# A change to a kernel

A Trainium2 kernel in raw Bass. Each change is traced through the code before it is run; then its result is given, and at the end why.

## The inputs

From the reference program:

~~~python
kernel_name = 'mk_adaln_d1_jaxref_r8_dbde34'
_drawn_inputs = setup_inputs
def setup_inputs(seed: int=0):
    np.random.seed(seed)
    _w = jnp.asarray
    def _L0_attn_setup():
        import jax, jax.numpy as jnp
        import numpy as np
        D_MODEL = 128
        NUM_HEADS = 16
        D_K = D_MODEL // NUM_HEADS
        ROPE_THETA = 10000.0
        def _apply_rope(t):
            S, dk = (t.shape[-2], t.shape[-1])
            inv_freq = 1.0 / ROPE_THETA ** (jnp.arange(0, dk, 2) / dk)
            angles = jnp.outer(jnp.arange(S), inv_freq)
            cos = jnp.repeat(jnp.cos(angles), 2, axis=-1).astype(t.dtype)
            sin = jnp.repeat(jnp.sin(angles), 2, axis=-1).astype(t.dtype)
            t_even = t[..., 0::2]
            t_odd = t[..., 1::2]
            t_rot = jnp.stack([-t_odd, t_even], axis=-1).reshape(t.shape)
            return t * cos + t_rot * sin
        key = jax.random.key(seed)
        kx, kq, kk, kv, ko = jax.random.split(key, 5)
        B, S = (4, 256)
        std = (2.0 / (D_MODEL + D_MODEL)) ** 0.5
        def w(k):
            return jax.random.truncated_normal(k, -3.0, 3.0, (D_MODEL, D_MODEL), jnp.float32) * std
        return {'x': jax.random.normal(kx, (B, S, D_MODEL), jnp.float32), 'Wq': w(kq), 'Wk': w(kk), 'Wv': w(kv), 'Wo': w(ko)}
    _L0_attn_in = _L0_attn_setup()
    def _L0_ffn_setup():
        import jax, jax.numpy as jnp
        import numpy as np
        B, S, D, T = (4, 512, 128, 8)
        key = jax.random.key(seed)
        k1, k2, k3, k4 = jax.random.split(key, 4)
        x = jax.random.normal(k1, (B, S, D), dtype=jnp.float32)
        tile_sigs = jax.random.normal(k2, (T, D), dtype=jnp.float32)
        bound = 1.0 / np.sqrt(D)
        W = jax.random.uniform(k3, (T, D, D), minval=-bound, maxval=bound, dtype=jnp.float32)
        b = jax.random.uniform(k4, (T, D), minval=-bound, maxval=bound, dtype=jnp.float32)
        return {'x': x, 'tile_sigs': tile_sigs, 'W': W, 'b': b}
    _L0_ffn_in = _L0_ffn_setup()
    _L0_c = _w((lambda *s: np.random.randn(*s).astype(np.float32) * 0.05)(2, 128))
    _L0_wmod = _w((lambda *s: np.random.randn(*s).astype(np.float32) * 0.05)(128, 6 * 128) * 128 ** (-0.5))
    _d = {'L0_attn_x': _L0_attn_in['x'], 'L0_attn_Wq': _L0_attn_in['Wq'], 'L0_attn_Wk': _L0_attn_in['Wk'], 'L0_attn_Wv': _L0_attn_in['Wv'], 'L0_attn_Wo': _L0_attn_in['Wo'], 'L0_ffn_tile_sigs': _L0_ffn_in['tile_sigs'], 'L0_ffn_W': _L0_ffn_in['W'], 'L0_ffn_b': _L0_ffn_in['b'], 'L0_c': _L0_c, 'L0_wmod': _L0_wmod}
    _x0 = _d['L0_attn_x']
    _d['L0_attn_x'] = jax.random.normal(jax.random.fold_in(jax.random.key(seed), 1), (2, 1024, 128), dtype=_x0.dtype)
    del _x0
    return _d
def setup_inputs(seed=0):
    import zlib
    import numpy as np
    out = dict(_drawn_inputs(seed))
    spreads = {}
    factors = {'L0_ffn_b': 4.694}
    for name, (base, spread) in spreads.items():
        noise = np.random.default_rng([zlib.crc32(name.encode()), seed]).standard_normal(out[name].shape)
        drawn = base * np.exp(spread * noise) if base else spread * noise
        out[name] = jnp.asarray(drawn.astype(out[name].dtype))
    for name, factor in factors.items():
        out[name] = (out[name] * factor).astype(out[name].dtype)
    return out
~~~

## The kernel

This version passes the check below. Parts that the changes do not touch are left out, as marked.

~~~python
from contextlib import ExitStack
import numpy as np
import concourse.bass as bass
from concourse import mybir
F32 = mybir.dt.float32
BF16 = mybir.dt.bfloat16
ALU = mybir.AluOpType
ACT = mybir.ActivationFunctionType
AX_X = mybir.AxisListType.X
P = 128
BATCH, SEQ, D = 2, 1024, 128
HEADS = 16
DK = D // HEADS
EXPERTS = 8
TILES = SEQ // P
CHUNK = 512
CT = CHUNK // P
GH = 4
GROUPS = BATCH * HEADS // GH
GPB = HEADS // GH
SCALE = float(DK) ** -0.5
EPS = 1e-5
COMBOS = 6
Q_PART = [0, 0, 0, 1, 1, 2]
K_PART = [0, 1, 2, 0, 1, 0]
SROWS = COMBOS * DK
ZROWS = 96
MROW = ZROWS
VW = 32
NEG = -1.0e30
def max_items():
    hi = [("diag", h, (i,)) for i in (4, 6) for h in (0, 1)]
    hi += [("wide", h, (6, 4)) for h in (0, 1)] + [("wide", h, (7, 5)) for h in (0, 1)]
    hi += [("two", h, (5, 4, 7, 4)) for h in (0, 1)]
    hi += [("full", h, (i, pr)) for i in range(4, 8) for pr in (0, 1) for h in (0, 1)]
    lo = [("diag", h, (i,)) for i in (0, 2) for h in (0, 1)]
    lo += [("wide", h, (2, 0)) for h in (0, 1)] + [("wide", h, (3, 1)) for h in (0, 1)]
    lo += [("two", h, (1, 0, 3, 0)) for h in (0, 1)]
    return hi, lo
HI, LO = max_items()
ITEMS = HI + LO
NI, NHI = len(ITEMS), len(HI)
STEPS = [(1, j) for j in range(8)] + [(0, j) for j in range(4)]
NS = len(STEPS)
PRING = 3
SHARE = [5, 5, 4, 4, 4, 2, 1, 1, 4, 3, 2, 1]
assert sum(SHARE) == NI and NS % PRING == 0
def held_by(engine, always, count, *waits):
    counts = [(s, n if isinstance(n, int) else engine.to_reg(n)) for s, n in waits]
    engine.wait_ge(always, count)
    for s, n in counts:
        engine.wait_ge(s, n)
def rope_tables():
    inv = (1.0 / np.float32(10000.0) ** (np.arange(0, DK, 2, dtype=np.float32) / np.float32(DK))).astype(np.float32)
    ang = np.outer(np.arange(SEQ, dtype=np.float32), inv).astype(np.float32)
    cos = np.repeat(np.cos(ang), 2, axis=-1)
    sin = np.repeat(np.sin(ang), 2, axis=-1)
    sin[:, 0::2] *= -1.0
    both = np.stack([cos, sin]).astype(np.float32).reshape(2, TILES, P, DK)
    return np.ascontiguousarray(both.transpose(2, 0, 1, 3))
def adaln_block_kernel(nc, x, wq, wk, wv, wo, sigs, w_ffn, b_ffn, cond, wmod, rope, out):
    x_t = x.rearrange("b (t p) d -> p (b t) d", p=P)
    out_t = out.rearrange("b (t p) d -> p (b t) d", p=P)
    parts_dram = nc.dram_tensor("parts_dram", (2, GROUPS * GH, COMBOS, DK, SEQ), BF16).ap()
    with ExitStack() as ctx:
        def sb(name, shape, dt=F32):
            return ctx.enter_context(nc.sbuf_tensor(name, shape, dt))
        def psum(name, shape):
            return ctx.enter_context(nc.psum_tensor(name, shape, F32))
        def sem(name):
            return ctx.enter_context(nc.semaphore(name))
        st = psum("st", [P, 4, CHUNK])
        ring = psum("ring", [P, 2, CHUNK])
        pv = psum("pv", [P, CHUNK])
        misc = psum("misc", [P, CHUNK])
        misc_bf = misc[:, 0:64].bitcast(BF16)
        ident = sb("ident", [P, P])
        ident_bf = sb("ident_bf", [P, P], BF16)
        causal = sb("causal", [P, P])
        ones = sb("ones", [P, P])
        mhalf = sb("mhalf", [P, CT])
        prio = sb("prio", [P, EXPERTS])
        rope_sb = sb("rope_sb", [P, 2, TILES, DK])
        x_sb = sb("x_sb", [P, BATCH * TILES, D])
        wqkv = sb("wqkv", [P, 3 * D])
        wo_sb = sb("wo_sb", [P, D])
        wmod_sb = sb("wmod_sb", [P, 6 * D])
        wffn = sb("wffn", [P, EXPERTS, D])
        brow = sb("brow", [P, CT, D])
        small = sb("small", [P, D])
        cond_t = sb("cond_t", [P, BATCH])
        cond_e = sb("cond_e", [P, BATCH])
        cond_1 = sb("cond_1", [P, BATCH])
        cond_r = sb("cond_r", [P, BATCH])
        silu_t = sb("silu_t", [P, BATCH])
        silu_bc = sb("silu_bc", [P, BATCH, P])
# ... lines 97 to 122 left out
        vg = [sb(f"vg{i}", [P, TILES, GH, VW]) for i in range(2)]
        prob = [sb(f"prob{i}", [P, GH, CHUNK]) for i in range(PRING)]
        junk = [sb(f"junk{i}", [P, P], BF16) for i in range(8)]
        pmax = sb("pmax", [P, 2, GH, CT, 4])
# ... lines 127 to 164 left out
        rmax_ready, msplit, mparts_ready = sem("rmax_ready"), sem("msplit"), sem("mparts_ready")
        mtp_full, mt_ready = sem("mtp_full"), sem("mt_ready")
        st_full, p_ready, masked, pv_done, vg_ready = sem("st_full"), sem("p_ready"), sem("masked"), sem("pv_done"), sem("vg_ready")
        u_ready, ut_full, rden_done, att_ready = sem("u_ready"), sem("ut_full"), sem("rden_done"), sem("att_ready")
        at_full, at_ready, wo_full, x2_ready = sem("at_full"), sem("at_ready"), sem("wo_full"), sem("x2_ready")
        stats2, aggr2, var2, rstd2, xh2_ready = sem("stats2"), sem("aggr2"), sem("var2"), sem("rstd2"), sem("xh2_ready")
# ... lines 171 to 177 left out
        def _(sp):
            for c in range(4):
                sp.dma_start(x_sb[:, CT * c:CT * c + CT, :], x_t[:, CT * c:CT * c + CT, :]).then_inc(x_in[c], 16)
            def store_parts(c):
                b = c // 2
                for ten in range(2):
                    sp.wait_ge(part3, 2 * c + ten + 1)
                    for combo in range(COMBOS):
                        part = (Q_PART, K_PART)[ten][combo]
                        sp.dma_start(
                            parts_dram[ten, HEADS * b:HEADS * b + HEADS, combo, :, CHUNK * (c % 2):CHUNK * (c % 2) + CHUNK],
                            parts[:, c % 2, ten, part, :]).then_inc(parts_out[c], 16)
            def load_stacks(a, par, hl):
                lo = CHUNK * hl
                for ten, stack in ((0, qs[par]), (1, ks[par])):
                    src = parts_dram[ten, bass.ds(GH * (2 * a + par), GH), :, :, lo:lo + CHUNK]
                    sp.dma_start(stack[0:SROWS, :, lo:lo + CHUNK], src.rearrange("h c d t -> (c d) h t")).then_inc(kq_in[par][hl], 16)
            def load_maxima(a, par, hl):
                sp.wait_ge(mt_ready, 2 * (2 * a + par) + (1 if hl else 2))
                for slot in range(GH):
                    dst = qs[par][MROW:MROW + 3, slot, CHUNK * hl:CHUNK * hl + CHUNK]
                    sp.dma_start(dst.rearrange("p (i q) -> p i q", i=CT),
                                 mt[par][hl][12 * slot:12 * slot + 12, :]).then_inc(m_in[par][hl], 16)
# ... lines 201 to 210 left out
            load_maxima(0, 0, 1)
            def group(a, par, loads, more):
                u = 2 * a + par
                load_maxima(a, par, 0)
                if loads:
                    held_by(sp, x_in[0], 16, (st_full, 2 * NS * u + 16))
                    load_stacks(a + 1, par, 1)
                if more:
                    load_maxima(a + par, 1 - par, 1)
                if loads:
                    held_by(sp, x_in[0], 16, (st_full, 2 * NS * (u + 1)))
                    load_stacks(a + 1, par, 0)
            group(0, 0, True, True)
# ... lines 224 to 235 left out
        def _(pe):
# ... lines 237 to 240 left out
            def modulation():
                pe.wait_ge(dve_c, 8)
                pe.wait_ge(wmod_in, 16)
                for n, j in enumerate((0, 1, 3, 4)):
                    last = pe.matmul(ring[:, 0, 16 + 2 * n:18 + 2 * n], wmod_sb[:, D * j:D * j + D], silu_t[:], start=True, stop=True)
                last.then_inc(mod_full, 1)
                for b in range(BATCH):
                    for n, j in enumerate((2, 5)):
                        last = pe.matmul(ring[:, 1, D * (2 * b + n):D * (2 * b + n + 1)], silu_bc[:, b, :],
                                         wmod_sb[:, D * j:D * j + D], start=True, stop=True)
                last.then_inc(gate_full, 1)
            def x_transposes(c):
                pe.wait_ge(xh_ready, c + 1)
                pe.wait_ge(ht_ready, c)
                for t in range(CT):
                    last = pe.transpose(misc[:, P * t:P * t + P], xh[:, t, :], ident[:])
                last.then_inc(xt_full, 1)
# ... lines 258 to 267 left out
                        last.then_inc(qk_full, 1)
                pe.wait_ge(v_read, c)
                for t in range(CT):
                    last = pe.matmul(pv[:, P * t:P * t + P], ht[:, P * t:P * t + P], wqkv[:, 2 * D:3 * D], start=True, stop=True)
                last.then_inc(v_full, 1)
            def qk_transposes(c):
                pe.wait_ge(roped_ready, 2 * (c + 1))
                if c == 0:
                    pe.wait_ge(gate_raw_ready, 1)
                for ten in range(2):
                    pe.wait_ge(res1, 2 * (c - 1) + ten + 1) if c else None
                    for t in range(CT):
                        last = pe.transpose(ring[:, ten, P * t:P * t + P], roped[:, t, D * ten:D * ten + D], ident[:])
                    last.then_inc(qkt_full, 1)
            modulation()
            x_transposes(0)
            projections(0)
            for c in range(4):
                if c < 3:
                    x_transposes(c + 1)
                    projections(c + 1)
                qk_transposes(c)
            def max_item(a, par, n):
                kind, half, what = ITEMS[n]
                q, k = qs[par], ks[par]
                if n == 0:
                    pe.wait_ge(kq_in[par][1], 32 * (a + 1))
                if n == NHI - 16:
                    pe.wait_ge(kq_in[par][0], 32 * (a + 1))
                pe.wait_ge(s_free, NI * (2 * a + par) + n + 1)
                bank = ring[:, n % 2, :]
                def mm(col, pair, i, j, w):
                    return pe.matmul(bank[:, col:col + P * w], q[0:ZROWS, 2 * pair + half, P * i:P * i + P],
                                     k[0:ZROWS, 2 * pair + half, P * j:P * (j + w)], start=True, stop=True)
                for pair in range(2):
                    if kind == "diag":
                        for m in range(2):
                            last = mm(P * (2 * m + pair), pair, what[0] + m, what[0] + m, 1)
                    elif kind == "wide":
                        last = mm(2 * P * pair, pair, what[0], what[1], 2)
                    elif kind == "two":
                        for m in range(2):
                            last = mm(P * (2 * m + pair), pair, what[2 * m], what[2 * m + 1], 1)
                    elif what[1] == pair:
                        last = mm(0, pair, what[0], 0, 4)
                last.then_inc(s_full, 1)
            def max_transpose(a, par, hl):
                u = 2 * a + par
                waits = [(mparts_ready, 2 * u + (1 if hl else 2))]
                if not hl:
                    waits.append((mt_ready, 2 * u + 1))
                elif not (isinstance(a, int) and u == 0):
                    waits.append((att_ready, 2 * u - 1))
                held_by(pe, const_done, 1, *waits)
                pe.transpose(misc_bf[0:GH * 3 * CT, :], msp[hl][:].rearrange("p s k i -> p (s k i)"), ident_bf[:]).then_inc(mtp_full, 1)
            def score_unit(a, par, k, pair):
                c, j = STEPS[k]
                u = 2 * a + par
                unit = 2 * k + pair
                if k == 0 and pair == 0:
                    pe.wait_ge(m_in[par][1], 64 * (a + 1))
                if k == 8 and pair == 0:
                    pe.wait_ge(m_in[par][0], 64 * (a + 1))
                pe.wait_ge(p_ready, 2 * NS * u + unit + 1)
                off = max(0, P * j - CHUNK * c)
                for half in range(2):
                    slot = 2 * pair + half
                    last = pe.matmul(st[:, 2 * (unit % 2) + half, off:CHUNK], ks[par][:, slot, P * j:P * j + P],
                                     qs[par][:, slot, CHUNK * c + off:CHUNK * (c + 1)], start=True, stop=True)
                last.then_inc(st_full, 1)
            def weighted_sum(a, par, k):
                c, j = STEPS[k]
                u = 2 * a + par
                off = max(0, P * j - CHUNK * c)
                if k == 0:
                    pe.wait_ge(vg_ready, u + 1)
                if j == 0:
                    pe.wait_ge(u_ready, 2 * u + (1 - c))
                if P * j >= CHUNK * c:
                    pe.wait_ge(masked, 8 * u + (k - 4) + 1)
                pe.wait_ge(p_ready, 2 * NS * u + 2 * k + 2 + 2)
                for s in range(GH):
                    last = pe.matmul(pv[VW * s:VW * s + VW, off:CHUNK], vg[par][:, j, s, :], prob[k % PRING][:, s, off:CHUNK],
                                     start=(j == 0), stop=(j == (7 if c else 3)))
                last.then_inc(pv_done, 1)
            def sum_transposes(u, c):
                pe.wait_ge(u_ready, 2 * u + (2 - c))
                for t in range(CT):
                    last = pe.transpose(misc[:, P * t:P * t + P], uo[c][:, P * t:P * t + P], ident[:])
                last.then_inc(ut_full, 1)
            def group(a, par, first, more):
                u = 2 * a + par
                na, npar = a + par, 1 - par
                n = 0
                for k in range(NS):
                    score_unit(a, par, k, 0)
                    share = SHARE[k] if more else 0
                    for i in range(share // 2):
                        max_item(na, npar, n)
                        n += 1
                    score_unit(a, par, k, 1)
                    if k >= 1:
                        weighted_sum(a, par, k - 1)
                    for i in range(share - share // 2):
                        max_item(na, npar, n)
                        n += 1
                    if k == 1:
                        max_transpose(a, par, 0)
                    if k == 2 and not first:
                        pe.wait_ge(mt_ready, 2 * u + 2)
                        sum_transposes(u - 1, 0)
                    if k == 9:
                        if first:
                            pe.wait_ge(mt_ready, 2 * u + 2)
                        else:
                            pe.wait_ge(att_ready, 2 * u)
                        sum_transposes(u, 1)
                    if k == 10 and more:
                        max_transpose(na, npar, 1)
                weighted_sum(a, par, NS - 1)
            pe.sem_inc(pv_done, PRING)
            pe.wait_ge(part3, 8)
            pe.wait_ge(res1, 8)
            pe.wait_ge(rot_ready, 8)
            pe.wait_ge(v_read, 4)
            for n in range(NI):
                max_item(0, 0, n)
            max_transpose(0, 0, 1)
            group(0, 0, True, True)
            with pe.Fori(0, 3) as it:
                group(it, 1, False, True)
                group(it + 1, 0, False, True)
            group(3, 1, False, False)
            pe.wait_ge(att_ready, 15)
            sum_transposes(7, 0)
            for e in range(4):
                b, cc = e // 2, e % 2
                pe.wait_ge(att_ready, 16)
                pe.wait_ge(h2t_ready, e)
                pe.wait_ge(oh_ready, e)
                for t in range(CT):
                    last = pe.transpose(st[:, 0, P * t:P * t + P],
                                        att[:, CT * cc + t, GPB * b:GPB * b + GPB, :].rearrange("p g e -> p (g e)"), ident[:])
                last.then_inc(at_full, 1)
                pe.wait_ge(at_ready, e + 1)
                pe.wait_ge(gates_ready, 1)
                for t in range(CT):
                    last = pe.matmul(st[:, 1, P * t:P * t + P], att_t[:, P * t:P * t + P], wo_g[:, b, :], start=True, stop=True)
                last.then_inc(wo_full, 1)
                pe.wait_ge(xh2_ready, e + 1)
                for t in range(CT):
                    last = pe.transpose(st[:, 2, P * t:P * t + P], xh[:, t, :], ident[:])
                last.then_inc(xt2_full, 1)
                pe.wait_ge(h2t_ready, e + 1)
                for t in range(CT):
                    last = pe.matmul(st[:, 3, EXPERTS * t:EXPERTS * (t + 1)], h2t[:, P * t:P * t + P], sign_t[:], start=True, stop=True)
                last.then_inc(sc_full, 1)
                def experts(t, hf):
                    n = 8 * e + 2 * t + hf
                    pe.wait_ge(y_used, n + 1)
                    pe.matmul(ring[:, n % 2, :], h2t[:, P * t:P * t + P],
                              wffn_g[:, b, 4 * hf:4 * hf + 4, :].rearrange("p t e -> p (t e)"), start=True, stop=True).then_inc(y_full, 1)
                experts(0, 0)
                experts(0, 1)
                pe.wait_ge(oh_ready, e + 1)
                pe.transpose(misc[:, 0:P], onehot[:].rearrange("p t e -> p (t e)"), ident[:]).then_inc(oht_full, 1)
                pe.wait_ge(oht_ready, e + 1)
                pe.matmul(pv[:], onehot_t[:], bias_g[:, b, :, :].rearrange("p t e -> p (t e)"), start=True, stop=True).then_inc(bias_full, 1)
                for t in range(1, CT):
                    experts(t, 0)
                    experts(t, 1)
        @block.scalar
        def _(act):
            act.dma_start(small[0:BATCH, :], cond).then_inc(small_in, 16)
            act.dma_start(small[32:32 + EXPERTS, :], sigs).then_inc(small_in, 16)
            act.dma_start(wmod_sb[:], wmod).then_inc(wmod_in, 16)
            for n, w in enumerate((wq, wk, wv)):
                act.dma_start(wqkv[:, D * n:D * n + D], w).then_inc(wqkv_in, 16)
            act.dma_start(rope_sb[:], rope).then_inc(rope_in, 16)
            act.dma_start(wo_sb[:], wo).then_inc(late_in, 16)
            act.dma_start(wffn[:], w_ffn.rearrange("t d e -> d t e")).then_inc(late_in, 16)
            act.wait_ge(const_done, 2)
            for t in range(CT):
# ... lines 451 to 454 left out
            def normed(c):
                b = c // 2
                act.wait_ge(xt_full, c + 1)
                if c:
                    act.wait_ge(v_full, c)
                nc.scalar.activation(ht[:], misc[:], ACT.Identity, bias=mod_t[:, 0, b:b + 1], scale=mod_t[:, 1, b:b + 1]).then_inc(ht_ready, 1)
            def copy_v(c):
                b = c // 2
                act.wait_ge(v_full, c + 1)
                nc.scalar.copy(v_tok[:, GPB * b:GPB * b + GPB, CT * (c % 2):CT * (c % 2) + CT, :].rearrange("p g t e -> p t g e"),
                               pv[:].rearrange("p (t g e) -> p t g e", t=CT, g=GPB)).then_inc(v_read, 1)
            def split(c):
                for ten in range(2):
                    act.wait_ge(qkt_full, 2 * c + ten + 1)
                    if c >= 2:
                        act.wait_ge(parts_out[c - 2], 16 * COMBOS * 2)
                    nc.scalar.copy(parts[:, c % 2, ten, 0, :], ring[:, ten, :]).then_inc(part1, 1)
                for ten in range(2):
                    act.wait_ge(res1, 2 * c + ten + 1)
                    nc.scalar.copy(parts[:, c % 2, ten, 1, :], resid[:, ten, :]).then_inc(part2, 1)
            normed(0)
            copy_v(0)
            for c in range(4):
                if c < 3:
                    normed(c + 1)
                    copy_v(c + 1)
                split(c)
            def copy_max(a, par, hl):
                u = 2 * a + par
                act.wait_ge(mtp_full, 2 * u + (1 if hl else 2))
                act.wait_ge(m_in[par][hl], 64 * a)
                nc.scalar.copy(mt[par][hl][:], misc_bf[0:GH * 3 * CT, :]).then_inc(mt_ready, 1)
            def probabilities(a, par, k):
                c, j = STEPS[k]
                u = 2 * a + par
                off = max(0, P * j - CHUNK * c)
                for pair in range(2):
                    unit = 2 * k + pair
                    if pair == 0:
                        act.wait_ge(pv_done, NS * u + k + 1)
                    act.wait_ge(st_full, 2 * NS * u + unit + 1)
                    b0 = 2 * (unit % 2)
                    nc.scalar.activation(prob[k % PRING][:, 2 * pair:2 * pair + 2, off:CHUNK], st[:, b0:b0 + 2, off:CHUNK],
                                         ACT.Exp, scale=SCALE).then_inc(p_ready, 1)
            def copy_sums(u, c, first):
                act.wait_ge(pv_done, PRING + NS * u + (8 if c else 12))
                if not first:
                    act.wait_ge(ut_full, 2 * u - (1 if c else 0))
                nc.scalar.copy(uo[c][:], pv[:]).then_inc(u_ready, 1)
            def group(a, par, first, more):
                u = 2 * a + par
                for k in range(NS):
                    probabilities(a, par, k)
                    if k == 0 and not first:
                        copy_sums(u - 1, 0, False)
                    if k == 1:
                        copy_max(a, par, 0)
                    if k == 8:
                        copy_sums(u, 1, first)
                    if k == 10 and more:
                        copy_max(a + par, 1 - par, 1)
            act.sem_inc(p_ready, 2)
            copy_max(0, 0, 1)
            group(0, 0, True, True)
            with act.Fori(0, 3) as it:
                group(it, 1, False, True)
                group(it + 1, 0, False, True)
            group(3, 1, False, False)
            copy_sums(7, 0, False)
            for e in range(4):
                b = e // 2
                act.wait_ge(at_full, e + 1)
                if e:
                    act.wait_ge(wo_full, e)
                nc.scalar.copy(att_t[:], st[:, 0, :]).then_inc(at_ready, 1)
                act.wait_ge(xt2_full, e + 1)
                if e:
                    act.wait_ge(y_full, 8 * e)
                nc.scalar.activation(h2t[:], st[:, 2, :], ACT.Identity, bias=mod_t[:, 2, b:b + 1], scale=mod_t[:, 3, b:b + 1]).then_inc(h2t_ready, 1)
                act.wait_ge(oht_full, e + 1)
                if e:
                    act.wait_ge(bias_full, e)
                nc.scalar.copy(onehot_t[:], misc[:, 0:P]).then_inc(oht_ready, 1)
        @block.vector
        def _(dve):
            dve.wait_ge(small_full, 1)
            nc.vector.tensor_copy(cond_t[:], ring[:, 0, 0:BATCH]).then_inc(dve_c, 1)
            nc.vector.tensor_scalar(sig_neg[:], st[:, 0, 0:EXPERTS], 0.0, None, ALU.is_lt).then_inc(dve_c, 1)
            dve.wait_ge(dve_c, 2)
            nc.vector.scalar_tensor_tensor(out=sign_t[:], in0=st[:, 0, 0:EXPERTS], scalar=0.0, in1=sig_neg[:],
                                           op0=ALU.is_gt, op1=ALU.subtract).then_inc(dve_c, 1)
            dve.wait_ge(exp_c, 1)
            nc.vector.tensor_scalar(cond_1[:], cond_e[:], 1.0, None, ALU.add).then_inc(dve_c, 1)
            dve.wait_ge(dve_c, 4)
            nc.vector.reciprocal(cond_r[:], cond_1[:]).then_inc(dve_c, 1)
            dve.wait_ge(dve_c, 5)
            nc.vector.tensor_tensor(silu_t[:], cond_t[:], cond_r[:], ALU.mult).then_inc(dve_c, 1)
            dve.wait_ge(dve_c, 6)
            for b in range(BATCH):
                nc.vector.tensor_scalar(silu_bc[:, b, :], ones[:], silu_t[:, b:b + 1], None, ALU.mult).then_inc(dve_c, 1)
            def norm(n, src, stat_s, aggr_s, var_s, rstd_s, out_s):
                for t in range(CT):
                    nc.vector.bn_stats(stats[:, t, :], src[:, t, :]).then_inc(stat_s, 1)
                dve.wait_ge(stat_s, CT * (n + 1))
                for t in range(CT):
                    nc.vector.bn_aggr(mv[:, t, :], stats[:, t, :]).then_inc(aggr_s, 1)
                dve.wait_ge(aggr_s, CT * (n + 1))
                nc.vector.tensor_scalar(var_eps[:], mv[:, :, 1], EPS, None, ALU.add).then_inc(var_s, 1)
                dve.wait_ge(rstd_s, n + 1)
                for t in range(CT):
                    last = nc.vector.tensor_scalar(xh[:, t, :], src[:, t, :], mv[:, t, 0:1], rstd[:, t:t + 1], ALU.subtract, ALU.mult)
                last.then_inc(out_s, 1)
            def front_norm(c):
                dve.wait_ge(x_in[c], 16)
                if c:
                    dve.wait_ge(xt_full, c)
                norm(c, x_sb[:, CT * c:CT * c + CT, :], stats_done, aggr_done, var_ready, rstd_ready, xh_ready)
# ... lines 572 to 588 left out
            def split(c):
                for ten in range(2):
                    dve.wait_ge(part1, 2 * c + ten + 1)
                    if c:
                        dve.wait_ge(part3, 2 * (c - 1) + ten + 1)
                    nc.vector.tensor_tensor(resid[:, ten, :], ring[:, ten, :], parts[:, c % 2, ten, 0, :], ALU.subtract).then_inc(res1, 1)
                for ten in range(2):
                    dve.wait_ge(part2, 2 * c + ten + 1)
                    nc.vector.tensor_tensor(parts[:, c % 2, ten, 2, :], resid[:, ten, :], parts[:, c % 2, ten, 1, :], ALU.subtract).then_inc(part3, 1)
            front_norm(0)
            dve.wait_ge(mod_full, 1)
            for n in range(4):
                last = nc.vector.tensor_scalar(mod_t[:, n, :], ring[:, 0, 16 + 2 * n:18 + 2 * n], float(n % 2), None, ALU.add)
            last.then_inc(mod_ready, 1)
            dve.wait_ge(gate_full, 1)
# ... lines 604 to 607 left out
            for c in range(4):
# ... lines 609 to 612 left out
                split(c)
            def max_item(a, par, n):
                kind, half, what = ITEMS[n]
                v = 2 * a + par
                if kind == "diag":
                    held_by(dve, const_done, 2, (s_full, NI * v + n + 1), (s_free, NI * v + n + 1))
                else:
                    dve.wait_ge(s_full, NI * v + n + 1)
                bank = ring[:, n % 2, :]
                hl = 1 if n < NHI else 0
                t0 = CT * hl
                def to(i, pair, part):
                    return pmax[:, hl, 2 * pair + half, i - t0, part:part + 1]
                if kind == "diag":
                    for m in range(2):
                        for pair in range(2):
                            blk = 2 * m + pair
                            last = nc.vector.tensor_tensor_reduce(
                                out=junk[4 * (n % 2) + blk][:], in0=bank[:, P * blk:P * blk + P], in1=causal[:], scale=1.0,
                                scalar=-3.0e38, op0=ALU.add, op1=ALU.max, accum_out=to(what[0] + m, pair, 0))
                elif kind == "wide":
                    i = what[0] - t0
                    last = nc.vector.tensor_reduce(pmax[:, hl, half:GH:2, i, 1], bank.rearrange("p (a k) -> p a k", a=2), AX_X, ALU.max)
                elif kind == "two":
                    i0, i1 = what[0] - t0, what[2] - t0
                    last = nc.vector.tensor_reduce(pmax[:, hl, half:GH:2, i0:i1 + 1:i1 - i0, 2].rearrange("p s i -> p i s"),
                                                   bank.rearrange("p (i a k) -> p i a k", i=2, a=2), AX_X, ALU.max)
                else:
                    last = nc.vector.tensor_reduce(to(what[0], what[1], 3), bank, AX_X, ALU.max)
                last.then_inc(s_free, 1)
            def row_max(a, par, hl):
                v = 2 * a + par
                dve.wait_ge(s_free, 2 + NI * v + (NHI if hl else NI))
                dve.wait_ge(mparts_ready, 2 * v + (1 if hl else 2) - (1 if hl else 2) ) if isinstance(a, int) and v == 0 else \
                    dve.wait_ge(mparts_ready, 2 * (v - 1) + (1 if hl else 2))
                nc.vector.tensor_reduce(rmax[hl][:], pmax[:, hl, :, :, :], AX_X, ALU.max).then_inc(rmax_ready, 1)
            def normalise(u, c):
                dve.wait_ge(ut_full, 2 * u + (2 - c))
                sums = misc[:].rearrange("p (t s e) -> p t s e", t=CT, s=GH)
                nc.vector.reciprocal(rden[c][:], sums[:, :, :, DK]).then_inc(rden_done, 1)
                dve.wait_ge(rden_done, 2 * u + (2 - c))
                out_ap = att[:, CT * c:CT * c + CT, bass.ds(u, 1), :].rearrange("p t o e -> p t (o e)")
                nc.vector.tensor_tensor(out_ap.rearrange("p t (s d) -> p t s d", s=GH), sums[:, :, :, 0:DK],
                                        rden[c][:].rearrange("p t (s o) -> p t s o", o=1).broadcast_to([P, CT, GH, DK]), ALU.mult).then_inc(att_ready, 1)
            def group(a, par, first, more):
                u = 2 * a + par
                na, npar = a + par, 1 - par
                for n in range(NI):
                    if more:
                        max_item(na, npar, n)
                    if n == 12 and not first:
                        normalise(u - 1, 0)
                    if n == NHI - 1 and more:
                        row_max(na, npar, 1)
                    if n == 32:
                        normalise(u, 1)
                if more:
                    row_max(na, npar, 0)
            dve.sem_inc(s_free, 2)
            dve.wait_ge(const_done, 2)
            for n in range(NI):
                max_item(0, 0, n)
                if n == NHI - 1:
                    row_max(0, 0, 1)
            row_max(0, 0, 0)
            group(0, 0, True, True)
            with dve.Fori(0, 3) as it:
                group(it, 1, False, True)
                group(it + 1, 0, False, True)
            group(3, 1, False, False)
            normalise(7, 0)
            dve.sem_inc(y_used, 2)
            for e in range(4):
                dve.wait_ge(wo_full, e + 1)
                if e:
                    dve.wait_ge(acc_step, 32 * e)
                    dve.wait_ge(xt2_full, e)
                nc.vector.tensor_tensor(x2[:].rearrange("p t d -> p (t d)"), x_sb[:, CT * e:CT * e + CT, :].rearrange("p t d -> p (t d)"),
                                        st[:, 1, :], ALU.add).then_inc(x2_ready, 1)
                dve.wait_ge(x2_ready, e + 1)
                norm(e, x2, stats2, aggr2, var2, rstd2, xh2_ready)
                dve.wait_ge(sc_full, e + 1)
                sv = st[:, 3, 0:CT * EXPERTS].rearrange("p (t e) -> p t e", t=CT)
                nc.vector.tensor_reduce(smax[:], sv, AX_X, ALU.max).then_inc(route, 1)
                dve.wait_ge(route, 4 * e + 1)
                nc.vector.tensor_tensor(sc[:], sv, smax[:].rearrange("p (t o) -> p t o", o=1).broadcast_to([P, CT, EXPERTS]), ALU.is_ge).then_inc(route, 1)
                dve.wait_ge(route, 4 * e + 2)
                nc.vector.tensor_tensor(sw[:], sc[:], prio[:].rearrange("p (o e) -> p o e", o=1).broadcast_to([P, CT, EXPERTS]), ALU.mult).then_inc(route, 1)
                dve.wait_ge(route, 4 * e + 3)
                nc.vector.tensor_reduce(swm[:], sw[:], AX_X, ALU.max).then_inc(route, 1)
                dve.wait_ge(route, 4 * e + 4)
                if e:
                    dve.wait_ge(oht_full, e)
                nc.vector.tensor_tensor(onehot[:, :, 0:EXPERTS], sw[:], swm[:].rearrange("p (t o) -> p t o", o=1).broadcast_to([P, CT, EXPERTS]),
                                        ALU.is_equal).then_inc(oh_ready, 1)
                dve.wait_ge(oh_ready, e + 1)
                for t in range(CT):
                    for hf in range(2):
                        n = 8 * e + 2 * t + hf
                        dve.wait_ge(y_full, n + 1)
                        for q in range(4):
                            k = 4 * hf + q
                            step = 32 * e + 8 * t + k
                            if k:
                                dve.wait_ge(acc_step, step)
                            nc.vector.scalar_tensor_tensor(out=acc[:, t, :], in0=ring[:, n % 2, P * q:P * q + P], scalar=onehot[:, t, k:k + 1],
                                                           in1=(acc if k else x2)[:, t, :], op0=ALU.mult, op1=ALU.add).then_inc(acc_step, 1)
                        dve.wait_ge(acc_step, step + 1)
                        dve.sem_inc(y_used, 1)
# ... lines 722 to 726 left out
        def _(pool):
            c_step = [0]
            own = sem("pool_own")
            def link(ins):
                c_step[0] += 1
                ins.then_inc(own, 1)
                pool.wait_ge(own, c_step[0])
# ... lines 734 to 760 left out
            def power(var_s, rstd_s, n):
                pool.wait_ge(var_s, n + 1)
                nc.gpsimd.tensor_tensor(rstd[:], var_eps[:], mhalf[:], ALU.pow).then_inc(rstd_s, 1)
            def add_rotated(c):
                if c:
                    pool.wait_ge(qkt_full, 2 * c)
                for h in range(2):
                    pool.wait_ge(rot_ready, 2 * c + h + 1)
                    nc.gpsimd.tensor_tensor(roped[:, 2 * h:2 * h + 2, :], rot_a[:, h, :, :], rot_b[:, h, :, :], ALU.add).then_inc(roped_ready, 1)
            power(var_ready, rstd_ready, 0)
            power(var_ready, rstd_ready, 1)
            add_rotated(0)
            for c in range(1, 4):
                if c < 3:
                    power(var_ready, rstd_ready, c + 1)
                add_rotated(c)
            pool.wait_ge(gate_raw_ready, 1)
            nc.gpsimd.tensor_scalar(gate_sg2[:], gate_raw[:], 0.0, 2.0, ALU.is_ge, ALU.mult).then_inc(pool_g, 1)
            pool.wait_ge(pool_g, 1)
            nc.gpsimd.tensor_scalar(gate_sgn[:], gate_sg2[:], -1.0, None, ALU.add).then_inc(pool_g, 1)
            pool.wait_ge(pool_g, 2)
            nc.gpsimd.tensor_tensor(gate_abs[:], gate_raw[:], gate_sgn[:], ALU.mult).then_inc(pool_g, 1)
            pool.wait_ge(pool_g, 3)
            nc.gpsimd.tensor_scalar(gate_big[:], gate_abs[:], 0.25, None, ALU.max).then_inc(pool_g, 1)
            pool.wait_ge(pool_g, 4)
            nc.gpsimd.tensor_tensor(gate[:], gate_big[:], gate_sgn[:], ALU.mult).then_inc(pool_g, 1)
            pool.wait_ge(pool_g, 5)
            pool.wait_ge(late_in, 16 * (2 + CT))
            pool.wait_ge(const_done, 2)
            def copy_v(u, par):
                held_by(pool, v_read, 4, *([] if isinstance(u, int) and u < 2 else [(pv_done, PRING + NS * (u - 1))]))
                src = v_tok[:, u, :, :] if isinstance(u, int) else v_tok[:, bass.ds(u, 1), :, :].rearrange("p o t e -> p (o t) e")
                nc.gpsimd.tensor_copy(vg[par][:, :, :, 0:DK], src.rearrange("p t (s d) -> p t s d", s=GH)).then_inc(vg_ready, 1)
            copy_v(0, 0)
            def split_max(a, par, hl):
                u = 2 * a + par
                n = 2 * u + (0 if hl else 1)
                held_by(pool, const_done, 2, (rmax_ready, n + 1), *([] if isinstance(n, int) and n < 2 else [(mtp_full, n - 1)]))
                nc.gpsimd.tensor_copy(msp[hl][:, :, 0, :], rmax[hl][:]).then_inc(msplit, 1)
                pool.wait_ge(msplit, 3 * n + 1)
                nc.gpsimd.tensor_tensor(mres[hl][:], rmax[hl][:], msp[hl][:, :, 0, :], ALU.subtract).then_inc(msplit, 1)
                held_by(pool, const_done, 2, (msplit, 3 * n + 2))
                nc.gpsimd.tensor_copy(msp[hl][:, :, 1, :], mres[hl][:]).then_inc(msplit, 1)
                pool.wait_ge(msplit, 3 * n + 3)
                nc.gpsimd.tensor_tensor(msp[hl][:, :, 2, :], mres[hl][:], msp[hl][:, :, 1, :], ALU.subtract).then_inc(mparts_ready, 1)
            def mask(a, par, k):
                c, j = STEPS[k]
                off = P * j - CHUNK * c
                held_by(pool, const_done, 2, (p_ready, 2 * NS * (2 * a + par) + 2 * k + 2 + 2))
                d = prob[k % PRING][:, :, off:off + P]
                nc.gpsimd.affine_select(out=d, in_=d, compare_op=ALU.is_ge, fill=0.0, base=0,
                                        pattern=[[0, GH], [1, P]], channel_multiplier=-1).then_inc(masked, 1)
            def group(a, par, first, more):
                u = 2 * a + par
                if not first:
                    split_max(a, par, 0)
                if more:
                    copy_v(u + 1, 1 - par)
                for k in range(4, NS):
                    mask(a, par, k)
                    if k == 6 and more:
                        split_max(a + par, 1 - par, 1)
            split_max(0, 0, 1)
            split_max(0, 0, 0)
            for b in range(BATCH):
                nc.gpsimd.tensor_tensor(wo_g[:, b, :], wo_sb[:], gate[:, 2 * b, :], ALU.mult).then_inc(pool_g, 1)
                gb = gate[:, 2 * b + 1, :].rearrange("p (o d) -> p o d", o=1)
                nc.gpsimd.tensor_tensor(wffn_g[:, b, :, :], wffn[:], gb.broadcast_to([P, EXPERTS, D]), ALU.mult).then_inc(pool_g, 1)
                nc.gpsimd.tensor_tensor(bias_g[:, b, :, :], brow[:], gb.broadcast_to([P, CT, D]), ALU.mult).then_inc(pool_g, 1)
            pool.wait_ge(pool_g, 11)
            pool.sem_inc(gates_ready, 1)
            group(0, 0, True, True)
            with pool.Fori(0, 3) as it:
                group(it, 1, False, True)
                group(it + 1, 0, False, True)
            group(3, 1, False, False)
            for e in range(4):
                power(var2, rstd2, e)
_INS = ["L0_attn_x", "L0_attn_Wq", "L0_attn_Wk", "L0_attn_Wv", "L0_attn_Wo", "L0_ffn_tile_sigs", "L0_ffn_W", "L0_ffn_b",
        "L0_c", "L0_wmod"]
def kernel(**inputs):
    import concourse.bacc as bacc
    from concourse.bass_utils import run_bass_kernel_spmd
    nc = bacc.Bacc("TRN2", target_bir_lowering=False, num_devices=1)
    arrays, args = {}, []
    for name in _INS:
        a = np.ascontiguousarray(inputs[name])
        arrays[f"in_{name}"] = a
        args.append(nc.dram_tensor(f"in_{name}", a.shape, mybir.dt.from_np(a.dtype), kind="ExternalInput").ap())
    tables = rope_tables()
    arrays["in_rope"] = tables
    args.append(nc.dram_tensor("in_rope", tables.shape, F32, kind="ExternalInput").ap())
    out = nc.dram_tensor("out_x", (BATCH, SEQ, D), F32, kind="ExternalOutput").ap()
    adaln_block_kernel(nc, *args, out)
    r = run_bass_kernel_spmd(nc, [arrays], core_ids=[0])
    return r.results[0]["out_x"]
~~~

## The check

Each version is built for the chip and then run in the instruction-level simulator with its race detector on. The run must end, and the outputs must be finite and agree with the reference within bounds. A version can fail by a data race, a semaphore race, a deadlock, NaN or inf, wrong values, a read of memory that it has not written, or a refusal by the build. The simulator fills memory that was never written with NaN and refuses most reads of bytes that still belong to an earlier tile.

## Change 1, to the kernel above

~~~diff
--- before.py
+++ after.py
@@ -43,8 +43,11 @@
 STEPS = [(1, j) for j in range(8)] + [(0, j) for j in range(4)]
 NS = len(STEPS)
 PRING = 3
-SHARE = [5, 5, 4, 4, 4, 2, 1, 1, 4, 3, 2, 1]
-assert sum(SHARE) == NI and NS % PRING == 0
+SHARE = [(2, 1, 1), (1, 2, 1), (1, 2, 1), (1, 1, 1), (1, 1, 1), (1, 1, 1), (1, 1, 1), (1, 1, 0),
+         (1, 1, 1), (1, 1, 1), (1, 1, 0), (1, 1, 0)]
+assert sum(map(sum, SHARE)) == NI and NS % PRING == 0
+NORM_AT = sum(map(sum, SHARE[:4]))
+LAG = 2
 def held_by(engine, always, count, *waits):
     counts = [(s, n if isinstance(n, int) else engine.to_reg(n)) for s, n in waits]
     engine.wait_ge(always, count)
@@ -314,10 +317,11 @@
             def max_transpose(a, par, hl):
                 u = 2 * a + par
                 waits = [(mparts_ready, 2 * u + (1 if hl else 2))]
-                if not hl:
-                    waits.append((mt_ready, 2 * u + 1))
-                elif not (isinstance(a, int) and u == 0):
-                    waits.append((att_ready, 2 * u - 1))
+                if isinstance(u, int) and u < 2 and (hl or u == 0):
+                    if u or not hl:
+                        waits.append((mt_ready, 2 if hl else 1))
+                else:
+                    waits.append((att_ready, 2 * u - (2 if hl else 1)))
                 held_by(pe, const_done, 1, *waits)
                 pe.transpose(misc_bf[0:GH * 3 * CT, :], msp[hl][:].rearrange("p s k i -> p (s k i)"), ident_bf[:]).then_inc(mtp_full, 1)
             def score_unit(a, par, k, pair):
@@ -359,32 +363,31 @@
                 u = 2 * a + par
                 na, npar = a + par, 1 - par
                 n = 0
+                def items(count):
+                    nonlocal n
+                    for _ in range(count if more else 0):
+                        max_item(na, npar, n)
+                        n += 1
                 for k in range(NS):
                     score_unit(a, par, k, 0)
-                    share = SHARE[k] if more else 0
-                    for i in range(share // 2):
-                        max_item(na, npar, n)
-                        n += 1
+                    items(SHARE[k][0])
+                    if k >= LAG:
+                        weighted_sum(a, par, k - LAG)
+                    elif not first:
+                        weighted_sum(a + par - 1, 1 - par, NS + k - LAG)
+                    items(SHARE[k][1])
                     score_unit(a, par, k, 1)
-                    if k >= 1:
-                        weighted_sum(a, par, k - 1)
-                    for i in range(share - share // 2):
-                        max_item(na, npar, n)
-                        n += 1
+                    items(SHARE[k][2])
                     if k == 1:
                         max_transpose(a, par, 0)
-                    if k == 2 and not first:
+                    if k == 3 and not first:
                         pe.wait_ge(mt_ready, 2 * u + 2)
                         sum_transposes(u - 1, 0)
                     if k == 9:
-                        if first:
-                            pe.wait_ge(mt_ready, 2 * u + 2)
-                        else:
-                            pe.wait_ge(att_ready, 2 * u)
+                        max_transpose(na, npar, 1) if more else None
+                    if k == 11:
+                        pe.wait_ge(*((mt_ready, 2 * u + 3) if more else (att_ready, 2 * u)))
                         sum_transposes(u, 1)
-                    if k == 10 and more:
-                        max_transpose(na, npar, 1)
-                weighted_sum(a, par, NS - 1)
             pe.sem_inc(pv_done, PRING)
             pe.wait_ge(part3, 8)
             pe.wait_ge(res1, 8)
@@ -398,6 +401,8 @@
                 group(it, 1, False, True)
                 group(it + 1, 0, False, True)
             group(3, 1, False, False)
+            for k in range(NS - LAG, NS):
+                weighted_sum(3, 1, k)
             pe.wait_ge(att_ready, 15)
             sum_transposes(7, 0)
             for e in range(4):
@@ -505,11 +510,11 @@
                 u = 2 * a + par
                 for k in range(NS):
                     probabilities(a, par, k)
-                    if k == 0 and not first:
+                    if k == 1 and not first:
                         copy_sums(u - 1, 0, False)
-                    if k == 1:
+                    if k == 2:
                         copy_max(a, par, 0)
-                    if k == 8:
+                    if k == 9:
                         copy_sums(u, 1, first)
                     if k == 10 and more:
                         copy_max(a + par, 1 - par, 1)
@@ -660,14 +665,13 @@
                 for n in range(NI):
                     if more:
                         max_item(na, npar, n)
-                    if n == 12 and not first:
+                    if n == NORM_AT and not first:
                         normalise(u - 1, 0)
                     if n == NHI - 1 and more:
                         row_max(na, npar, 1)
-                    if n == 32:
-                        normalise(u, 1)
                 if more:
                     row_max(na, npar, 0)
+                normalise(u, 1)
             dve.sem_inc(s_free, 2)
             dve.wait_ge(const_done, 2)
             for n in range(NI):
@@ -818,7 +822,7 @@
                     copy_v(u + 1, 1 - par)
                 for k in range(4, NS):
                     mask(a, par, k)
-                    if k == 6 and more:
+                    if k == 7 and more:
                         split_max(a + par, 1 - par, 1)
             split_max(0, 0, 1)
             split_max(0, 0, 0)
~~~

### Trace

1. Hunks in order.
   - `SHARE` becomes triples; `NORM_AT` and `LAG = 2` are new.
   - `max_transpose` gets new waits on `mt_ready`/`att_ready` (PSUM bank `misc`).
   - PE `group`: `weighted_sum` lags by two steps and spills into the next group (`pv`, `prob`, `vg`, `pv_done`). `sum_transposes(u-1,0)` moves from k=2 to 3, `max_transpose(next,1)` from 10 to 9, `sum_transposes(u,1)` from 9 to 11.
   - PE tail: two more `weighted_sum(3, 1, k)`.
   - ACT: `copy_sums(u-1,0)` moves to k=1, `copy_max` to 2, `copy_sums(u,1)` to 9.
   - DVE: `normalise(u-1,0)` at `NORM_AT`; `normalise(u,1)` at the end of the group.
   - Pool: `split_max(next,1)` after mask 7 instead of 6.

2. Counts. The triples sum to 4,4,4,3,3,3,3,2,3,3,2,2 = 36. `HI` has 4+2+2+2+16 = 26 and `LO` 10, so NI = 36 and the assertion holds. `NORM_AT` = 15. The cumulative items are 4,8,12,15,18,21,24,26,29,32,34,36. `items` uses `nonlocal n` on a local of `group`, which is legal Python.

3. Spilled sums: are the indices right? `weighted_sum(a + par - 1, 1 - par, NS + k - LAG)` gives (a, 0) for par=1 and (a-1, 1) for par=0, so u-1 in both. For group(it+1,0) that is (it,1). k=0,1 give steps 10 and 11. The first group skips them and the tail runs (3,1,10) and (3,1,11). Every u therefore gets 12 sums, in order, and `pv_done` counts stay 3+12u+k+1.

4. Does the prob ring of 3 survive a lag of 2? `probabilities(k)` waits `pv_done >= NS*u + k + 1`; three are pre-credited, so sum k-3 must be done. PE issues sum k-3 in step k-1, ahead of `score_unit(k, ...)`. Trip k=0 of u=1 waits for 13: ten sums, so sum 9 of u=0, issued in step 11 of group 0. k=1 needs sum 10, issued in step 0 of group 1, and overwrites prob[1], which is 10 % 3. k=2 needs sum 11, issued in step 1. No slot is overwritten early, and the ring does not stall PE.

5. Could PE and ACT block each other inside a step? `score_unit(k,0)` waits `p_ready >= 24u+2k+1`; with two credits that is unit 2k-2, which is prob k-1 pair 0, needing sum k-4. `weighted_sum(k-2)` needs both units of prob k-2, which ACT has done before prob k-1. `score_unit(k,1)` needs unit 2k-1. All of these lie earlier on ACT, with their inputs earlier on PE.

6. `pv` accumulator. `copy_sums(u,1)` waits `pv_done` 3+12u+8, so sum 7, issued in PE step 9. ACT does it after prob 9. `weighted_sum(8)` waits `u_ready >= 2u+1` and is issued in step 10 after `score_unit(10,0)`, which needs only prob 9. `copy_sums(u-1,0)` waits for 12 sums of u-1; the last is issued in step 1 of group u, and ACT copies after prob 1. `weighted_sum(0)` of u waits `u_ready >= 2u`, in step 2. The bank is never written during a copy. j=0 starts at column 0 with start=True in each slot's own 32-partition quadrant, and the PSUM page of the Trainium skill makes the clear per bank and quadrant, so the four slots do not disturb each other.

7. `vg`: sums of u-1 now read `vg[1-par]` during group u, where Pool runs `copy_v(u + 1, 1 - par)`. Its wait is `PRING + NS*(u+1-1)` = 3+12u, all sums of u-1. For u+1=2 that is 15, met after PE's step 1 of group 1. `copy_v(1)` has no `pv_done` wait, and vg[1] has no earlier reader among the sums. Pool stands at that wait before mask 4, but `split_max(a, par, 0)` precedes it, so PE's step 1 `max_transpose` is not held by it. Sum 11 of u-1 needs `masked` 8(u-1)+8, given in Pool's previous group.

8. `misc`, in PE order: k=1 T(u,0); k=3 S(u-1,0); k=9 T(u+1,1); k=11 S(u,1); then T(u+1,0).
   - T(u,0) waits `att_ready` 2u-1, which is `normalise(u-1,1)`, the reader of the previous S(u-1,1). For u=0 it waits `mt_ready` 1.
   - S(u-1,0) waits `mt_ready` 2u+2, `copy_max(u,0)`.
   - T(u+1,1) waits `att_ready` 2(u+1)-2 = 2u, `normalise(u-1,0)`; for u+1=1 the branch gives `mt_ready` 2, the copy of T(0,0).
   - S(u,1) waits `mt_ready` 2u+3, the copy of T(u+1,1); in the last group `att_ready` 14, `normalise(6,0)`.

   In the loop `a` is not an int, so group 1's T(1,0) takes the else branch: `att_ready` 1, correct. u=7 is an int but not below 2: 13, correct. The reader of each tenant finishes before the next write.

9. Order on counters. DVE's order is normalise (u-1,0), then (u,1), so `att_ready` and `rden_done` rise as before. `ut_full` rises as S(u-1,0)=2u, S(u,1)=2u+1, and `u_ready` in the same order. `mtp_full` is T(u,0)=2u+2, then T(u+1,1)=2u+3. Each counter keeps one engine as incrementer in these phases apart from its initial credit, so no wait can be met by a foreign increment. `uo[1]` reuse: `ut_full >= 2u-1` is S(u-1,1). `uo[0]`: for u-1 it waits 2u-2, S(u-2,0). `rden[1]` is rewritten only after `ut_full` 2u+1, which PE reaches after its `att_ready` 2u-1 wait.

10. DVE against PE: can `normalise(u-1,0)` at n=15 hang? It follows item 15, issued in PE step 4, while S(u-1,0) ends step 3. S waits for `copy_max(u,0)` after prob 2 and for `u_ready` 2u; both come earlier. Items 0 to 14 do not need the normalise. At the group end `normalise(u,1)` needs S(u,1), which follows all 36 items; S needs `copy_sums(u,1)` and `copy_max(u+1,1)`, neither waiting for this DVE place. Next group, PE item 2 waits until DVE passes normalise, whose transposes precede it on PE.

11. The tightest loop is T(u+1,1) at k=9. It needs `mparts_ready` 2u+3, from Pool after mask 7, from `row_max(...,1)` after item 25. PE has issued 26 items by step 7. `row_max` waits `mparts_ready` 2u+1, old. Mask 7 needs prob 7, done before step 9. Mask 8, behind the split, is needed only by sum 8 in step 10. ACT's `copy_max` at k=10 follows prob 10, whose scores PE issues after T, without needing the copy.

12. SP. `load_maxima(u,0)` waits 2u+2, then `st_full` through k=7, then `load_maxima(u+1,1)` on 2u+3, raised at ACT k=10. `score_unit` k=8 needs m_in[par][0], fed after ACT k=2; next group's k=0 needs m_in[npar][1]. No cycle. The qs row it overwrites belongs to u-1, whose scores ended before group u. SP lines left out are not judged.

13. Tail. `weighted_sum(3,1,11)` precedes `att_ready` 15, raised by `normalise(7,1)` after S(7,1). `copy_sums(7,0)` waits 3+84+12 = 99, exactly the total. `sum_transposes(7, 0)` waits `u_ready` 16 and `att_ready` 15, so `misc` is free.

14. Weighing. No operand kind is new, no buffer grows, and arithmetic is unchanged. The riskiest access is the spilled sum reading `vg[1-par]` and `prob` in the next group; `copy_v`'s wait on 3+12u and ACT's `pv_done` wait close it. The `misc` tenants are closed by the rewritten waits. The forecast is a pass, the remaining doubt being unseen lines and a subtle ordering seen only by the detector.

Verdict before the run: it passes the check (chance of passing: 90 in 100).

### Result

The version passed the check.

## Why change 1 passed

A near version failed with a data race:

~~~text
PsumBankConflict: PSUM bank conflict (core 0): PE WRITE(misc) and the earlier DVE READ(misc) both use PSUM bank 7, partitions 0-31, and nothing orders them: the earlier instruction is DVE instruction #885 and engine PE is only synchronized with DVE instructions through #883.
Prior Instruction I-3598 : DVE TensorTensor wait:S[rden_done]>=14 out=[dt.float32@att_set+192:[[2048, 128], [256, 4], [1, 32]]] in=[dt.float32@misc_set:[[512, 128], [32, 16], [1, 8]], dt.float32@rden0_set:[[16, 128], [1, 16], [0, 8]]] op=AluOpType.mult  update:S[att_ready]++1
[cut]
~~~

From that version to this one:

~~~diff
--- before.py
+++ after.py
@@ -387,5 +387,5 @@
                         max_transpose(na, npar, 1) if more else None
                     if k == 11:
-                        pe.wait_ge(mt_ready, 2 * u + (3 if more else 2))
+                        pe.wait_ge(*((mt_ready, 2 * u + 3) if more else (att_ready, 2 * u)))
                         sum_transposes(u, 1)
             pe.sem_inc(pv_done, PRING)
~~~

`misc` is one PSUM bank with many tenants, and the tightest handover is in the last group, `group(3, 1, False, False)`, u = 7. With `more` false no `max_transpose` stands between `sum_transposes(6, 0)` at k = 3 and `sum_transposes(7, 1)` at k = 11. PE must therefore wait itself for the DVE reads of the first. `(att_ready, 2 * u)` asks for 14, which is the increment of `normalise(6, 0)`, as `normalise(u-1, 0)` raises the counter to 2u.

The near version waited for `mt_ready` 2·7 + 2 = 16 there. PE had already waited for that value at k = 3, before the transposes that `normalise(6, 0)` reads, so it orders nothing after that read. The message names the pair: a PE write of `misc` against the DVE multiply into `att_set+192` (6·32) with `rden0_set` and `S[rden_done]>=14`, the values of u = 6, c = 0.

In the other groups `mt_ready` 2u + 3 is the copy of T(u+1,1). That transpose waited for `att_ready` 2u, or in group 0 there was no earlier normalise. The rule, two engines on one bank and 32-partition quadrant must be ordered, is in the message and on the PSUM page.

The trace in hindsight. The forecast was right. Step 8 decided it: it lists the tenants of `misc` in PE order and gives "in the last group `att_ready` 14, `normalise(6,0)`", the wait that the near version lacks. Recounted, 2·7 = 14 is that increment. Step 14 ranked the spilled reads of `vg` and `prob` as riskiest, while the near version broke at `misc`, whose waits step 8 had closed. Step 12 leaves the unprinted SP lines unjudged; the pass settles that doubt and the one about the detector for the simulator, and nothing about the chip, where it is not run.

To carry over. When a change moves PE writes into a shared PSUM bank, list the bank's tenants for the last group as well, where skipped transposes remove transitive waits, and check that each wait counts the previous tenant's reader rather than a value already met.
